# A change to a kernel

A Trainium2 kernel in raw Bass. Each change is traced through the code before it is run; then its result is given, and at the end why.

## The inputs

From the reference program:

~~~python
kernel_name = 'mk_gps_d2_gnn_r8_1b6e70'
~~~

The reference program's inputs, by name, type and shape:

~~~text
x: float32 [2500, 256]
src: int32 [42500]
dst: int32 [42500]
edge_type_8: int32 [42500]
L0_gnn_basis: float32 [4, 256, 256]
L0_gnn_comp: float32 [8, 4]
L0_gnn_loop_weight: float32 [256, 256]
L0_gnn_bias_param: float32 [256]
L0_mix_Wqkv: float32 [768, 256]
L0_mix_bqkv: float32 [768]
L0_mix_Wproj: float32 [256, 256]
L0_mix_bproj: float32 [256]
L0_mix_temperature: float32 [1, 8, 1, 1]
L0_ffn_gate_w: float32 [256, 8]
L0_ffn_gate_b: float32 [8]
L0_ffn_W1: float32 [8, 256, 512]
L0_ffn_b1: float32 [8, 512]
L0_ffn_W2: float32 [8, 512, 256]
L0_ffn_b2: float32 [8, 256]
L1_gnn_W: float32 [8, 256, 64]
L1_gnn_a: float32 [8, 128]
L1_gnn_Wo: float32 [512, 256]
L1_gnn_bo: float32 [256]
L1_mix_Wq: float32 [256, 256]
L1_mix_Wkv: float32 [512, 256]
L1_mix_Wproj: float32 [256, 256]
L1_mix_bproj: float32 [256]
L1_ffn_Wr: float32 [256, 8]
L1_ffn_br: float32 [8]
L1_ffn_W1: float32 [8, 256, 256]
L1_ffn_b1: float32 [8, 256]
L1_ffn_g1: float32 [8, 256]
L1_ffn_be1: float32 [8, 256]
L1_ffn_m1: float32 [8, 256]
L1_ffn_v1: float32 [8, 256]
L1_ffn_W2: float32 [8, 256, 256]
L1_ffn_b2: float32 [8, 256]
L1_ffn_g2: float32 [8, 256]
L1_ffn_be2: float32 [8, 256]
L1_ffn_m2: float32 [8, 256]
L1_ffn_v2: float32 [8, 256]
L1_ffn_Wo: float32 [8, 256, 256]
L1_ffn_bo: float32 [8, 256]
~~~

## The kernel

This version passes the check below. Parts that the changes do not touch are left out, as marked.

~~~python
from contextlib import ExitStack, contextmanager
import concourse.bass as bass
from concourse import mybir
F32 = mybir.dt.float32
F16 = mybir.dt.float16
I32 = mybir.dt.int32
ALU = mybir.AluOpType
ACT = mybir.ActivationFunctionType
AX = mybir.AxisListType.X
ds = bass.ds
P = 128
N = 2500
T = -(-N // P)
NP = T * P
LAST = N - (T - 1) * P
D = 256
K = D // P
E = 42500
EP, EC = 125, 340
# ... lines 20 to 23 left out
CW = CB + CB % 2
H = 8
DH = D // H
SUP = 2
# ... lines 28 to 39 left out
        self.eng, self.sem, self.base, self.k = eng, sem, 0, 0
# ... lines 41 to 53 left out
        self.base, self.k = start + n * per, 0
# ... lines 55 to 59 left out
def tensors(nc, ctx):
    def sb(name, shape, dt=F32):
        return ctx.enter_context(nc.sbuf_tensor(name, shape, dt))
    def ps(name, shape, dt=F32):
        return ctx.enter_context(nc.psum_tensor(name, shape, dt))
    sems = []
    def sem(name):
        sems.append(nc.alloc_semaphore(name))
        return sems[-1]
    @ctx.callback
    def _():
        nc.clear_and_free_semaphores(sems)
        nc.all_engine_barrier()
    return sb, ps, sem
def layernorm_stats(dve, link, st, stats, mean, var, taken=False):
# ... lines 75 to 84 left out
    link(dve.scalar_tensor_tensor(out=s[:, :, 3], in0=s[:, :, 0], scalar=0.25, in1=s[:, :, 0], op0=ALU.mult, op1=ALU.mult))
# ... lines 86 to 88 left out
        sb, ps, sem = tensors(nc, ctx)
# ... lines 90 to 109 left out
        base = sb("base", [P, T])
# ... lines 111 to 113 left out
        p_t = ps("p_c", [P, 2, D])
# ... lines 115 to 119 left out
        dv = sem("dv")
        counted = sem("counted")
        prefixed = sem("prefixed")
        block = ctx.enter_context(nc.Block())
        NCONST = 18
        @block.sync
        def _(sp):
            sp.dma_start(st.x[:, 0:(T - 1) * D].rearrange("p (t d) -> p t d", d=D),
                         io["x"][0:(T - 1) * P, :].rearrange("(t p) d -> p t d", p=P)).then_inc(x_in, 16)
            sp.wait_ge(x_cleared, 1)
            sp.dma_start(st.x[0:LAST, (T - 1) * D:T * D], io["x"][(T - 1) * P:N, :]).then_inc(x_in, 16)
            sp.wait_ge(x_in, 32)
# ... lines 132 to 209 left out
        def _(pe):
            pe.wait_ge(consts, NCONST)
            pe.wait_ge(counted, 1)
            pe.matmul(p_t[:, 0, 0:T], ones[0:EP, :], tcount[:, :], start=True, stop=True)
            pe.matmul(p_t[0:EP, 1, 0:T], upper[0:EP, 0:EP], tcount[:, :], start=True, stop=True).then_inc(prefixed, 1)
def front0(nc, io, st):
    with ExitStack() as ctx:
        sb, ps, sem = tensors(nc, ctx)
# ... lines 218 to 224 left out
        stats = sb("stats", [P, T * 6])
        mean = sb("mean", [P, T])
        rstd = sb("rstd", [P, T])
        sd = sb("sd", [P, T])
        xn = sb("xn", [P, 2, D])
        xT = sb("xT", [P, 2, D])
# ... lines 231 to 242 left out
        p_t = ps("p_t", [P, 2, 512])
# ... lines 244 to 247 left out
        w_in = sem("w_in")
        dv = sem("dv1")
        var_ready = sem("var_ready")
        sd_ready = sem("sd_ready")
# ... lines 252 to 255 left out
        xn_ready = sem("xn_ready")
        transposed = sem("transposed")
        xT_ready = sem("xT_ready")
# ... lines 259 to 269 left out
        block = ctx.enter_context(nc.Block())
# ... lines 271 to 317 left out
            def norm(t, u):
                dve.wait_ge(transposed, t + 1)
                dve.tensor_scalar(xn[:, u], st.x[:, ds(t * D, D)], mean[:, ds(t, 1)], rstd[:, ds(t, 1)],
                                  ALU.subtract, ALU.mult).then_inc(xn_ready, 1)
# ... lines 322 to 434 left out
BATCH = 4
# ... lines 436 to 443 left out
CH = FQ // P + 1
BL = T // 4
def mix0_and_gather(nc, io, st):
    RING = 6
    BF16 = mybir.dt.bfloat16
    with ExitStack() as ctx:
        sb, ps, sem = tensors(nc, ctx)
        rows = sb("rows", [P, RING, BATCH, D])
# ... lines 452 to 460 left out
        qT = sb("qT0", [P, 2, 2, 4 * P], BF16)
        ident_b = sb("ident_b", [P, P], BF16)
        turn_b = sb("turn_b", [3 * DH, 2 * DH], BF16)
        sel = sb("sel", [3 * DH + 1, CH + 1, P], BF16)
# ... lines 465 to 471 left out
        p_y = ps("p_y", [P, 512])
        p_qT = ps("p_qT", [P, 2, 512], BF16)
        dv = sem("dv2")
# ... lines 475 to 495 left out
        y_used = sem("y_used")
# ... lines 497 to 500 left out
        block = ctx.enter_context(nc.Block())
# ... lines 502 to 513 left out
        def _(pool):
            for s in range(NBATCH):
                r = s % RING
                if s >= RING:
                    pool.wait_ge(agg_done, GR * (s - RING + 1))
                for j in range(BATCH):
                    at = s * BATCH + j
                    pool.indirect_dma_start(rows[:, r, j], None, st.h_rows,
                                            bass.IndirectOffsetOnAxis(ap=st.row_rel[:, at:at + 1], axis=0)).then_inc(gathered[r], 16)
# ... lines 523 to 679 left out
        def _(act):
            def spread_keys(n):
# ... lines 682 to 686 left out
                src = kx[:, n % 3].rearrange("p i t c -> p (i t) c")
# ... lines 688 to 738 left out
        def _(pe):
# ... lines 740 to 781 left out
            def choose(q, c, i):
# ... lines 783 to 791 left out
                pe.matmul(p_sel[:, i], sel[:, c], qT[0:3 * DH + 1, q % 2, i], start=True, stop=True).then_inc(sel_ready, 1)
# ... lines 793 to 803 left out
            def turn_y(q):
                pe.wait_ge(y_copied, q + 1)
                if q:
                    pe.wait_ge(y_used, q)
# ... lines 808 to 840 left out
def out0(nc, io, st):
    NO = 4
    with ExitStack() as ctx:
        sb, ps, sem = tensors(nc, ctx)
# ... lines 845 to 849 left out
        p_t = ps("p_t0", [P, 2, 512])
        p_o = ps("p_o0", [P, NO, 512])
        w_in = sem("w_in0")
        dv = sem("dv3")
# ... lines 854 to 858 left out
        block = ctx.enter_context(nc.Block())
        @block.sync
        def _(sp):
            sp.dma_start(w_p[:, :, :], io["wproj0"].rearrange("(k p) o -> p k o", p=P)).then_inc(w_in, 16)
            sp.dma_start(b_a[:, :], io["L0_mix_bproj"].partition_broadcast(P)).then_inc(w_in, 16)
            sp.dma_start(b_b[:, :], io["L0_gnn_bias_param"].partition_broadcast(P)).then_inc(w_in, 16)
        @block.vector
        def _(dve):
# ... lines 867 to 881 left out
            dve.wait_ge(dv, link.base + link.k)
        @block.scalar
        def _(act):
            mixed = st.qk[:, 0:H * T * DH].rearrange("p (h t e) -> p h t e", h=H, t=T)
            def gather(t):
                if t >= 3:
                    act.wait_ge(transposed, t - 2)
                nc.scalar.copy(a[:, t % 3].rearrange("p (h e) -> p h e", h=H), mixed[:, :, t]).then_inc(a_ready, 1)
            gather(0)
            gather(1)
            for t in range(T):
# ... lines 893 to 897 left out
                nc.scalar.copy(aT[:, t % 2], p_t[:, t % 2, 0:D]).then_inc(aT_ready, 1)
        @block.tensor
        def _(pe):
            def turn(t):
                pe.wait_ge(a_ready, t + 1)
                if t >= 2:
                    pe.wait_ge(aT_ready, t - 1)
                for k in range(K):
                    last = pe.transpose(p_t[:, t % 2, k * P:(k + 1) * P], a[:, t % 3, k * P:(k + 1) * P], st.ident[:, :])
                last.then_inc(transposed, 1)
            turn(0)
            pe.wait_ge(w_in, 48)
            for t in range(T):
                if t + 1 < T:
                    turn(t + 1)
                pe.wait_ge(aT_ready, t + 1)
                if t >= NO:
                    pe.wait_ge(o_used, t - NO + 1)
                for k in range(K):
# ... lines 917 to 1043 stand in the diff
NBLK = T // BT
NCH = 2 * T
NBM = (2 * NP + NE * (P - 1)) // P
def route0(nc, io, st):
    with ExitStack() as ctx:
        sb, ps, sem = tensors(nc, ctx)
        mean = sb("mean_m", [P, T])
        sd = sb("sd_m", [P, T])
        rstd = sb("rstd_m", [P, T])
        xn = sb("xn_m", [P, T * D])
        xT = sb("xT_m", [P, 2, 2 * D])
        w_g = sb("w_g_m", [P, K, NE])
        b_g = sb("b_g_m", [P, NE])
        lg = sb("lg_m", [P, T, NE])
        top = sb("top_m", [P, T])
        cand = sb("cand_m", [P, T, NE])
        rest = sb("rest_m", [P, T, NE])
        prob = sb("prob_m", [P, T, NE])
        sel = sb("sel_m", [P, 2, T, NE])
        weight = sb("weight_m", [P, 2, T])
        order = sb("order_m", [P, NE])
# ... lines 1065 to 1076 left out
        base = sb("base_m", [P, NE])
# ... lines 1078 to 1088 left out
        after = sb("after_m", [1, NBM, NE])
        owner = sb("owner_m", [1, NBM])
        p_t = ps("p_t_m", [P, 2, 512])
        p_g = ps("p_g_m", [P, 512])
# ... lines 1093 to 1095 left out
        w_in = sem("w_in_m")
        dv = sem("dv_m")
# ... lines 1098 to 1101 left out
        var_ready = sem("var_ready_m")
        sd_ready = sem("sd_ready_m")
        xn_ready = sem("xn_ready_m")
        transposed = sem("transposed_m")
        xT_ready = sem("xT_ready_m")
        gated = sem("gated_m")
        lg_ready = sem("lg_ready_m")
        ex_ready = sem("ex_ready_m")
# ... lines 1110 to 1113 left out
        block = ctx.enter_context(nc.Block())
# ... lines 1115 to 1118 left out
        def _(sp):
            sp.dma_start(w_g[:, :, :], io["L0_ffn_gate_w"].rearrange("(k p) o -> p k o", p=P)).then_inc(w_in, 16)
            sp.dma_start(b_g[:, :], io["L0_ffn_gate_b"].partition_broadcast(P)).then_inc(w_in, 16)
            sp.dma_start(st.x_acc[0:NP, :].rearrange("(t p) d -> p t d", p=P),
                         st.x[:, :].rearrange("p (t d) -> p t d", d=D)).then_inc(x_kept, 16)
            sp.dma_start(st.x_acc[NP:NP + P, :], st.x[:, 0:D]).then_inc(x_kept, 16)
            for g in range(T // BT):
                sp.wait_ge(xn_ready, BT * (g + 1))
                sp.dma_start(st.xn_table[g * BT * P:(g + 1) * BT * P, :].rearrange("(t p) d -> p t d", p=P),
                             xn[:, g * BT * D:(g + 1) * BT * D].rearrange("p (t d) -> p t d", d=D)).then_inc(xn_kept, 16)
            sp.wait_ge(x_kept, 32)
            sp.wait_ge(xn_kept, 16 * (T // BT))
        @block.gpsimd
        def _(pool):
            pool.iota(order[:, :], pattern=[[-1, NE]], base=NE, channel_multiplier=0,
                      allow_small_or_imprecise_dtypes=True).then_inc(consts, 1)
            pool.iota(token[:, :, :], pattern=[[0, 2], [P, T]], base=1, channel_multiplier=1,
                      allow_small_or_imprecise_dtypes=True).then_inc(consts, 1)
            pool.iota(block_n[:, :], pattern=[[1, NBM]], base=0, channel_multiplier=0,
                      allow_small_or_imprecise_dtypes=True).then_inc(consts, 1)
            pool.iota(spare[:, :], pattern=[[0, 1]], base=NP + 1, channel_multiplier=1,
                      allow_small_or_imprecise_dtypes=True).then_inc(consts, 1)
# ... lines 1141 to 1145 left out
            pool.affine_select(out=upper[:, :], in_=upper[:, :], compare_op=ALU.is_gt, fill=0.0,
                               base=0, pattern=[[1, P]], channel_multiplier=-1).then_inc(consts, 1)
            pool.memset(keep[:, :].rearrange("p (e c) -> p e c", e=NE)[:, :, 0:1], 0.0).then_inc(consts, 1)
        @block.vector
        def _(dve):
            link = Link(dve, dv)
            layernorm_stats(dve, link, st, st.stats, mean, sd, taken=True)
            dve.sem_inc(var_ready, 1)
            dve.wait_ge(sd_ready, 1)
            link(dve.reciprocal(rstd[:, :], sd[:, :]))
            for t in range(T):
                dve.tensor_scalar(xn[:, t * D:(t + 1) * D], st.x[:, t * D:(t + 1) * D], mean[:, t:t + 1], rstd[:, t:t + 1],
                                  ALU.subtract, ALU.mult).then_inc(xn_ready, 1)
            dve.wait_ge(w_in, 32)
            dve.wait_ge(gated, T)
            wide = [P, T, NE]
# ... lines 1162 to 1165 left out
            dve.sem_inc(lg_ready, 1)
            dve.wait_ge(ex_ready, 1)
# ... lines 1168 to 1171 left out
            left = prob
            for n in range(2):
# ... lines 1174 to 1178 left out
                if n == 0:
                    link(dve.scalar_tensor_tensor(out=rest[:, :, :], in0=sel[:, 0], scalar=-4.0, in1=prob[:, :, :],
                                                  op0=ALU.mult, op1=ALU.add))
                    left = rest
# ... lines 1183 to 1228 left out
        def _(act):
            act.wait_ge(var_ready, 1)
            nc.scalar.activation(sd[:, :], sd[:, :], ACT.Sqrt).then_inc(sd_ready, 1)
            for q in range(T // 2):
                act.wait_ge(transposed, q + 1)
                if q > 1:
                    act.wait_ge(gated, 2 * (q - 1))
                nc.scalar.copy(xT[:, q % 2], p_t[:, q % 2]).then_inc(xT_ready, 1)
            act.wait_ge(lg_ready, 1)
            nc.scalar.activation(lg[:, :, :], lg[:, :, :], ACT.Exp).then_inc(ex_ready, 1)
        @block.tensor
        def _(pe):
            def turn(q):
                pe.wait_ge(xn_ready, 2 * q + 2)
                if q > 1:
                    pe.wait_ge(xT_ready, q - 1)
                for k in range(2 * K):
                    last = pe.transpose(p_t[:, q % 2, k * P:(k + 1) * P], xn[:, q * 2 * D + k * P:q * 2 * D + (k + 1) * P], st.ident[:, :])
                last.then_inc(transposed, 1)
            def gate(q):
# ... lines 1249 to 1275 left out
        def _(sp):
            for e in range(NE):
                sp.dma_start(st.w1[:, e * K * HID0:(e + 1) * K * HID0].rearrange("p (k o) -> p k o", k=K),
                             io["L0_ffn_W1"][e].rearrange("(k p) o -> p k o", p=P)).then_inc(st.moe_w_in, 16)
                sp.dma_start(st.w2[:, e * HS * D:(e + 1) * HS * D].rearrange("p (k o) -> p k o", k=HS),
                             io["L0_ffn_W2"][e].rearrange("(k p) o -> p k o", p=P)).then_inc(st.moe_w_in, 16)
            sp.dma_start(st.b1_all[:, :], io["moe_b1"]).then_inc(st.moe_w_in, 16)
            sp.dma_start(st.b2_all[:, :], io["L0_ffn_b2"].rearrange("e d -> (e d)").partition_broadcast(P)).then_inc(st.moe_w_in, 16)
def moe0(nc, io, st):
    RX = 6
    RY = 3
    with ExitStack() as ctx:
        sb, ps, sem = tensors(nc, ctx)
        xg = sb("xg", [P, RX, D])
        xT = sb("xT_g", [P, 2, D])
# ... lines 1291 to 1296 left out
        p_t = ps("p_tg", [P, 2, 512])
        p_y = ps("p_yg", [P, 2, 512])
        gathered = [sem(f"gathered_x{r}") for r in range(RX)]
        x_turned = sem("x_turned")
        xT_ready = sem("xT_ready_g")
# ... lines 1302 to 1305 left out
        y_ready = sem("y_ready_g")
# ... lines 1307 to 1310 left out
        block = ctx.enter_context(nc.Block())
# ... lines 1312 to 1331 left out
        def _(sp):
            sp.wait_ge(scattered, 16 * NBM)
            sp.dma_start(st.x[:, :].rearrange("p (t d) -> p t d", d=D),
                         st.x_acc[0:NP, :].rearrange("(t p) d -> p t d", p=P)).then_inc(x_back, 16)
            sp.wait_ge(x_back, 16)
# ... lines 1337 to 1359 left out
            def take_x(k):
                act.wait_ge(x_turned, k + 1)
                if k > 1:
                    act.wait_ge(h_ready, k - 1)
                nc.scalar.copy(xT[:, k % 2], p_x[:, k % 2, 0:D]).then_inc(xT_ready, 1)
# ... lines 1365 to 1432 left out
        sb, ps, sem = tensors(nc, ctx)
        stats = sb("stats1", [P, T * 6])
        mean = sb("mean1", [P, T])
        sd = sb("sd1", [P, T])
        rstd = sb("rstd1", [P, T])
        xn = sb("xn1", [P, 2, D])
        xT = sb("xT1", [P, 2, D])
# ... lines 1440 to 1460 left out
        p_t = ps("p_t1", [P, 2, 512])
# ... lines 1462 to 1465 left out
        w_in = sem("w_in1")
        dv = sem("dv_front1")
        var_ready = sem("var_ready1")
        sd_ready = sem("sd_ready1")
        wa_ready = sem("wa_ready1")
        xn_ready = sem("xn_ready1")
        transposed = sem("transposed1")
        xT_ready = sem("xT_ready1")
# ... lines 1474 to 1496 left out
        block = ctx.enter_context(nc.Block())
# ... lines 1498 to 1518 left out
        def _(pool):
            pool.memset(st.acc[:, :], 0.0).then_inc(acc_cleared, 1)
            pool.wait_ge(acc_cleared, 1)
# ... lines 1522 to 1528 left out
            def norm(t):
                if t >= 2:
                    dve.wait_ge(transposed, t - 1)
                dve.tensor_scalar(xn[:, t % 2], st.x[:, t * D:(t + 1) * D], mean[:, t:t + 1], rstd[:, t:t + 1],
                                  ALU.subtract, ALU.mult).then_inc(xn_ready, 1)
# ... lines 1534 to 1624 left out
            def take_x(t):
                act.wait_ge(transposed, t + 1)
                if t >= 2:
                    act.wait_ge(h_ready, t - 1)
                nc.scalar.copy(xT[:, t % 2], p_t[:, t % 2, 0:D]).then_inc(xT_ready, 1)
# ... lines 1630 to 1649 left out
            def turn(t):
                pe.wait_ge(xn_ready, t + 1)
                if t >= 2:
                    pe.wait_ge(xT_ready, t - 1)
                for k in range(K):
                    last = pe.transpose(p_t[:, t % 2, k * P:(k + 1) * P], xn[:, t % 2, k * P:(k + 1) * P], st.ident[:, :])
                last.then_inc(transposed, 1)
# ... lines 1657 to 1696 left out
def segment_bound(nc, io, st):
    RING = 3
    with ExitStack() as ctx:
        sb, ps, sem = tensors(nc, ctx)
        rows = sb("rows_z", [P, RING, SUP, H])
# ... lines 1702 to 1712 left out
        dv = sem("dv_z")
        sum_ready = sem("sum_ready")
        ln_ready = sem("ln_ready")
        block = ctx.enter_context(nc.Block())
# ... lines 1717 to 1730 left out
        def _(dve):
# ... lines 1732 to 1738 left out
            wide = dve.value_load(st.wide_flag[0:1, 0:1], min_val=0, max_val=1)
# ... lines 1740 to 1763 left out
        def _(act):
            wide = act.value_load(st.wide_flag[0:1, 0:1], min_val=0, max_val=1)
            with act.If(wide > 0):
                act.wait_ge(sum_ready, 1)
                nc.scalar.activation(zsum[:, :], zsum[:, :], ACT.Ln).then_inc(ln_ready, 1)
        @block.tensor
        def _(pe):
            wide = pe.value_load(st.wide_flag[0:1, 0:1], min_val=0, max_val=1)
# ... lines 1772 to 1782 left out
def attend(nc, io, st):
    RING = 6
# ... lines 1785 to 1789 left out
    with ExitStack() as ctx:
        sb, ps, sem = tensors(nc, ctx)
        rows = sb("rows_g", [P, RING, BATCH, ROW1])
# ... lines 1793 to 1802 left out
        dv = sem("dv_g")
# ... lines 1804 to 1811 left out
        ex_ready = sem("ex_ready_g")
# ... lines 1813 to 1816 left out
        block = ctx.enter_context(nc.Block())
        @block.gpsimd
        def _(pool):
            for s in range(NBATCH):
                r = s % RING
                if s >= RING:
                    pool.wait_ge(agg_done, GR * (s - RING + 1))
                for j in range(BATCH):
                    at = s * BATCH + j
                    pool.indirect_dma_start(rows[:, r, j], None, st.g_table,
                                            bass.IndirectOffsetOnAxis(ap=st.row_src[:, at:at + 1], axis=0)).then_inc(gathered[r], 16)
        @block.sync
        def _(sp):
            for s in range(NBATCH):
                if s >= NR:
                    sp.wait_ge(ohT_ready, s - NR + 1)
                sp.dma_start(where[:, s % NR], st.d_table[s * BATCH:(s + 1) * BATCH, :].partition_broadcast(P)).then_inc(where_in[s % NR], 16)
        @block.vector
        def _(dve):
# ... lines 1836 to 1868 left out
            dve.tensor_tensor(parts[:, :, 2], s3, parts[:, :, 1], ALU.subtract).then_inc(split, 1)
# ... lines 1870 to 1886 left out
        def _(act):
            def one_hot(s):
                for j in range(BATCH):
                    at = s * BATCH + j
# ... lines 1891 to 1895 left out
                nc.scalar.activation(oh[:, s % RING], away[:, s % 2], ACT.Relu, bias=one[:, 0:1], scale=-1.0).then_inc(oh_ready, 1)
# ... lines 1897 to 1909 left out
            for s in range(NBATCH):
                act.wait_ge(score_ready, s + 1)
                nc.scalar.activation(rows[:, s % RING, :, HF:], score[:, s % 2], ACT.Exp)
                nc.scalar.activation(p_n[:, s % NR, EX:EX + BATCH * H].rearrange("p (j h) -> p j h", j=BATCH), score[:, s % 2],
                                     ACT.Exp).then_inc(ex_ready, 1)
# ... lines 1915 to 1950 left out
def out1(nc, io, st):
    with ExitStack() as ctx:
        sb, ps, sem = tensors(nc, ctx)
# ... lines 1954 to 1961 left out
        at = sb("at", [P, 2, D])
# ... lines 1963 to 1965 left out
        p_t = ps("p_to", [P, 2, 512])
# ... lines 1967 to 1969 left out
        w_in = sem("w_ino")
        dv = sem("dvo")
# ... lines 1972 to 1983 left out
        block = ctx.enter_context(nc.Block())
        @block.sync
        def _(sp):
            sp.dma_start(w_o[:, :, :], io["L1_gnn_Wo"].rearrange("(k p) o -> p k o", p=P)).then_inc(w_in, 16)
# ... lines 1988 to 1993 stand in the diff
            link = Link(dve, dv)
            acc = st.acc[:, :].rearrange("p (t r) -> p t r", t=T)
            link(dve.tensor_scalar(den[:, :, :], acc[:, :, HF:], 1e-30, None, ALU.max))
            link(dve.reciprocal(den[:, :, :], den[:, :, :]))
# ... lines 1998 to 2052 left out
            dve.wait_ge(dv, link.base + link.k)
        @block.scalar
        def _(act):
            def take_on(t):
# ... lines 2057 to 2059 left out
                nc.scalar.copy(onT[:, t % 2], p_t[:, t % 2]).then_inc(onT_ready, 1)
            def take_at(t):
# ... lines 2062 to 2064 left out
                nc.scalar.copy(atT[:, t % 2], p_s[:, t % 2, 0:D]).then_inc(atT_ready, 1)
            take_on(0)
            take_at(0)
            for t in range(T + 1):
# ... lines 2069 to 2071 left out
                if t >= 1:
                    act.wait_ge(e_asked, t)
                    nc.scalar.activation(yn[:, (t - 1) % 2], yn[:, (t - 1) % 2], ACT.Exp).then_inc(e_ready, 1)
        @block.tensor
        def _(pe):
# ... lines 2077 to 2102 left out
            for t in range(T):
# ... lines 2104 to 2112 left out
                if t + 1 < T:
                    turn_at(t + 1)
                pe.wait_ge(atT_ready, t + 1)
                for k in range(K):
# ... lines 2117 to 2145 stand in the diff
        h1_ready = sem("h1_ready")
        p2_ready = sem("p2_ready")
# ... lines 2148 to 2174 stand in the diff
                link(dve.reciprocal(v, v))
                link(dve.tensor_tensor(g, g, v, ALU.mult))
# ... lines 2177 to 2183 stand in the diff
                if m:
                    dve.wait_ge(y_used, m)
                for j in range(BT):
                    tile = (n // NE) * BT + j
                    r = rows(n, j)
                    out = st.x[0:r, tile * D:(tile + 1) * D]
                    last = dve.tensor_tensor(out, out, p_y[0:r, m % 2, j], ALU.add)
# ... lines 2191 to 2219 stand in the diff
                    act.wait_ge(p1_ready, K * n + s + 1)
                    nc.scalar.activation(h1[:, n % 2, s, 0:cols(n)], p_1[:, s, 0:cols(n)], ACT.Relu, bias=par["b1"][:, c:c + 1],
                                         scale=par["g1"][:, c:c + 1]).then_inc(h1_ready, 1)
            def relu2(n):
                if n > 1:
                    act.wait_ge(y_ready, sum_of(n - 2) + 1)
                for s in range(K):
                    c = (n % NE) * K + s
# ... lines 2228 to 2251 stand in the diff
                    for k in range(K):
                        last = pe.matmul(p_1[:, s, 0:cols(n)], st.f1[:, e, k, s * P:(s + 1) * P], st.xnT[:, k, at:at + cols(n)],
                                         start=k == 0, stop=k == K - 1)
                    last.then_inc(p1_ready, 1)
# ... lines 2256 to 2261 stand in the diff
                    for k in range(K):
                        last = pe.matmul(p_2[:, s, 0:cols(n)], st.f2[:, e, k, s * P:(s + 1) * P], h1[:, n % 2, k, 0:cols(n)],
                                         start=k == 0, stop=k == K - 1)
# ... lines 2265 to 2279 stand in the diff
                    r = rows(n, j)
# ... lines 2281 to 2307 stand in the diff
        def sb(name, shape, dt=F32):
            return ctx.enter_context(nc.sbuf_tensor(name, shape, dt))
        st.x = sb("x", [P, T * D])
        st.ident = sb("ident", [P, P])
        st.iota = sb("iota", [P, P])
        st.rowmask = sb("rowmask", [P, 1])
        st.stats = sb("x_stats", [P, T * 6])
        st.row_rel = sb("row_rel", [P, NSLOT], I32)
        st.row_src = sb("row_src", [P, NSLOT + 2 * SUP], I32)
        st.dloc = sb("dloc", [P, NSLOT + 2 * SUP])
        st.tile_of = sb("tile_of", [1, NSUP + 2], I32)
        st.h_table = nc.dram_tensor("h_table", (NP, R * D), F32).ap()
        st.h_rows = st.h_table.rearrange("n (r d) -> (n r) d", r=R)
        with ExitStack() as layer0:
            st.qk = layer0.enter_context(nc.sbuf_tensor("qk", [P, 2 * H * T * DH], F32))[:, :]
            st.v1 = layer0.enter_context(nc.sbuf_tensor("v1", [P, H * T * (DH + 1)], F32))[:, :]
# ... lines 2324 to 2335 left out
        st.moe_w_in = ctx.enter_context(nc.semaphore("moe_w_in"))
        st.xn_table = nc.dram_tensor("xn_table", (NP, D), F32).ap()
        st.x_acc = nc.dram_tensor("x_acc", (NP + P, D), F32).ap()
        with ExitStack() as moe:
            st.w1 = moe.enter_context(nc.sbuf_tensor("w1", [P, NE * K * HID0], F32))
            st.w2 = moe.enter_context(nc.sbuf_tensor("w2", [P, NE * HS * D], F32))
            st.b1_all = moe.enter_context(nc.sbuf_tensor("b1_all", [P, NE * HS], F32))
            st.b2_all = moe.enter_context(nc.sbuf_tensor("b2_all", [P, NE * D], F32))
            st.from_tok = moe.enter_context(nc.sbuf_tensor("from_tok", [P, NBM], I32))
            st.to_tok = moe.enter_context(nc.sbuf_tensor("to_tok", [P, NBM], I32))
            st.slot_w = moe.enter_context(nc.sbuf_tensor("slot_w", [P, NBM], F32))
            st.block_e = moe.enter_context(nc.sbuf_tensor("block_e", [1, NBM], I32))
# ... lines 2348 to 2355 stand in the diff
        with ExitStack() as gat:
            st.s_all = gat.enter_context(nc.sbuf_tensor("s_all", [P, T * 2 * H], F32))
            st.s_max = gat.enter_context(nc.sbuf_tensor("s_max", [P, H], F32))
            st.s_unit = gat.enter_context(nc.sbuf_tensor("s_unit", [P, H], F32))
# ... lines 2360 to 2379 stand in the diff
    from concourse import mybir as _mybir
    from concourse.bass_utils import run_bass_kernel_spmd as _run
    arrays = {name: _np.asarray(a) for name, a in inputs.items()}
    arrays["wqkv0"] = arrays.pop("L0_mix_Wqkv").T
# ... lines 2384 to 2393 left out
    io, fed = {}, {}
# ... lines 2395 to 2397 left out
        io[name] = nc.dram_tensor(f"in_{name}", a.shape, _mybir.dt.from_np(a.dtype), kind="ExternalInput").ap()
# ... lines 2399 to 2402 left out
~~~

## The check

Each version is built for the chip and then run in the instruction-level simulator with its race detector on. The run must end, and the outputs must be finite and agree with the reference within bounds. A version can fail by a data race, a semaphore race, a deadlock, NaN or inf, wrong values, a read of memory that it has not written, or a refusal by the build. The simulator fills memory that was never written with NaN and refuses most reads of bytes that still belong to an earlier tile.

## Change 1, to the kernel above

~~~diff
--- before.py
+++ after.py
@@ -917,127 +917,6 @@
                     last = pe.matmul(p_o[:, t % NO, 0:D], aT[:, t % 2, k * P:(k + 1) * P], w_p[:, k], start=k == 0, stop=k == K - 1)
                 last.then_inc(o_ready, 1)
 NE = 8
-def normalise_and_route(nc, io, st, gate, bias, top2, tag):
-    with ExitStack() as ctx:
-        sb, ps, sem = tensors(nc, ctx)
-        mean = sb("mean" + tag, [P, T])
-        sd = sb("sd" + tag, [P, T])
-        rstd = sb("rstd" + tag, [P, T])
-        xn = sb("xn" + tag, [P, 2, D])
-        xT = sb("xT" + tag, [P, 2, D])
-        w_g = sb("w_g" + tag, [P, K, NE])
-        b_g = sb("b_g" + tag, [P, NE])
-        lg = sb("lg" + tag, [P, T, NE])
-        top = sb("top" + tag, [P, T])
-        cand = sb("cand" + tag, [P, T, NE])
-        rest = sb("rest" + tag, [P, T, NE])
-        sel = sb("sel" + tag, [P, 2, T, NE])
-        order = sb("order" + tag, [P, NE])
-        p_t = ps("p_t" + tag, [P, 2, 512])
-        p_g = ps("p_g" + tag, [P, 2, 512])
-        w_in = sem("w_in" + tag)
-        dv = sem("dv" + tag)
-        ordered = sem("ordered" + tag)
-        var_ready = sem("var_ready" + tag)
-        sd_ready = sem("sd_ready" + tag)
-        xn_ready = sem("xn_ready" + tag)
-        transposed = sem("transposed" + tag)
-        xT_ready = sem("xT_ready" + tag)
-        g_ready = sem("g_ready" + tag)
-        g_used = sem("g_used" + tag)
-        lg_ready = sem("lg_ready" + tag)
-        ex_ready = sem("ex_ready" + tag)
-        block = ctx.enter_context(nc.Block())
-        @block.sync
-        def _(sp):
-            sp.dma_start(w_g[:, :, :], io[gate].rearrange("(k p) o -> p k o", p=P)).then_inc(w_in, 16)
-            sp.dma_start(b_g[:, :], io[bias].partition_broadcast(P)).then_inc(w_in, 16)
-        @block.gpsimd
-        def _(pool):
-            pool.iota(order[:, :], pattern=[[-1, NE]], base=NE, channel_multiplier=0,
-                      allow_small_or_imprecise_dtypes=True).then_inc(ordered, 1)
-        @block.vector
-        def _(dve):
-            link = Link(dve, dv)
-            layernorm_stats(dve, link, st, st.stats, mean, sd, taken=True)
-            dve.sem_inc(var_ready, 1)
-            dve.wait_ge(sd_ready, 1)
-            link(dve.reciprocal(rstd[:, :], sd[:, :]))
-            dve.wait_ge(w_in, 32)
-            dve.sem_inc(g_used, 2)
-            def norm(t, u):
-                dve.wait_ge(transposed, t + 1)
-                dve.tensor_scalar(xn[:, u], st.x[:, ds(t * D, D)], mean[:, ds(t, 1)], rstd[:, ds(t, 1)],
-                                  ALU.subtract, ALU.mult).then_inc(xn_ready, 1)
-            def take(t, u):
-                dve.wait_ge(g_ready, t + 1)
-                dve.tensor_tensor(lg[:, :, :].rearrange("p t e -> p (t e)")[:, ds(t * NE, NE)], p_g[:, u, 0:NE],
-                                  b_g[:, :], ALU.add).then_inc(g_used, 1)
-            norm(0, 0)
-            norm(1, 1)
-            with dve.Fori(0, T // 2 - 1) as i:
-                for u in range(2):
-                    norm(2 * i + 2 + u, u)
-                    take(2 * i + u, u)
-            for u in range(2):
-                take(T - 2 + u, u)
-            dve.wait_ge(g_used, T + 2)
-            wide = [P, T, NE]
-            link(dve.tensor_reduce(top[:, :], lg[:, :, :], AX, ALU.max))
-            link(dve.tensor_tensor(lg[:, :, :], lg[:, :, :], top[:, :].unsqueeze(2).broadcast_to(wide), ALU.subtract))
-            dve.sem_inc(lg_ready, 1)
-            dve.wait_ge(ex_ready, 1)
-            link(dve.tensor_reduce(top[:, :], lg[:, :, :], AX, ALU.add))
-            link(dve.reciprocal(top[:, :], top[:, :]))
-            cw = st.cw[:, :].rearrange("p (t e) -> p t e", e=NE)
-            link(dve.tensor_tensor(cw, lg[:, :, :], top[:, :].unsqueeze(2).broadcast_to(wide), ALU.mult))
-            if top2:
-                dve.wait_ge(ordered, 1)
-                left = cw
-                for n in range(2):
-                    link(dve.tensor_reduce(top[:, :], left, AX, ALU.max))
-                    link(dve.tensor_tensor(cand[:, :, :], left, top[:, :].unsqueeze(2).broadcast_to(wide), ALU.is_ge))
-                    link(dve.tensor_tensor(cand[:, :, :], cand[:, :, :], order[:, :].unsqueeze(1).broadcast_to(wide), ALU.mult))
-                    link(dve.tensor_reduce(top[:, :], cand[:, :, :], AX, ALU.max))
-                    link(dve.tensor_tensor(sel[:, n], cand[:, :, :], top[:, :].unsqueeze(2).broadcast_to(wide), ALU.is_equal))
-                    if n == 0:
-                        link(dve.scalar_tensor_tensor(out=rest[:, :, :], in0=sel[:, 0], scalar=-4.0, in1=cw, op0=ALU.mult, op1=ALU.add))
-                        left = rest[:, :, :]
-                link(dve.tensor_tensor(sel[:, 0], sel[:, 0], sel[:, 1], ALU.add))
-                link(dve.tensor_tensor(cw, cw, sel[:, 0], ALU.mult))
-        @block.scalar
-        def _(act):
-            act.wait_ge(var_ready, 1)
-            nc.scalar.activation(sd[:, :], sd[:, :], ACT.Sqrt).then_inc(sd_ready, 1)
-            act.sem_inc(xT_ready, 2)
-            with act.Fori(0, T // 2) as i:
-                for u in range(2):
-                    t = 2 * i + u
-                    act.wait_ge(transposed, t + 3)
-                    act.wait_ge(g_used, t + 1)
-                    nc.scalar.copy(xT[:, u], p_t[:, u, 0:D])
-                    nc.scalar.copy(st.xnT[:, :, ds(t * P, P)], p_t[:, u, 0:D].rearrange("p (k n) -> p k n", k=K)).then_inc(xT_ready, 1)
-            act.wait_ge(lg_ready, 1)
-            nc.scalar.activation(lg[:, :, :], lg[:, :, :], ACT.Exp).then_inc(ex_ready, 1)
-        @block.tensor
-        def _(pe):
-            pe.sem_inc(transposed, 2)
-            pe.wait_ge(w_in, 32)
-            with pe.Fori(0, T // 2) as i:
-                for u in range(2):
-                    t = 2 * i + u
-                    pe.wait_ge(xn_ready, t + 1)
-                    pe.wait_ge(xT_ready, t + 1)
-                    for k in range(K):
-                        last = pe.transpose(p_t[:, u, k * P:(k + 1) * P], xn[:, u, k * P:(k + 1) * P], st.ident[:, :])
-                    last.then_inc(transposed, 1)
-                for u in range(2):
-                    t = 2 * i + u
-                    pe.wait_ge(xT_ready, t + 3)
-                    pe.wait_ge(g_used, t + 1)
-                    for k in range(K):
-                        last = pe.matmul(p_g[:, u, 0:NE], xT[:, u, k * P:(k + 1) * P], w_g[:, k], start=k == 0, stop=k == K - 1)
-                    last.then_inc(g_ready, 1)
 HID0 = 512
 HS = HID0 // P
 BT = 4
@@ -1988,6 +1867,14 @@
             sp.dma_start(w_p[:, :, :], io["wproj1"].rearrange("(k p) o -> p k o", p=P)).then_inc(w_in, 16)
             sp.dma_start(b_o[:, :], io["L1_gnn_bo"].partition_broadcast(P)).then_inc(w_in, 16)
             sp.dma_start(b_p[:, :], io["L1_mix_bproj"].partition_broadcast(P)).then_inc(w_in, 16)
+            sp.dma_start(st.w_g[:, :, :], io["L1_ffn_Wr"].rearrange("(k p) o -> p k o", p=P)).then_inc(st.par_in, 16)
+            sp.dma_start(st.b_g[:, :], io["L1_ffn_br"].partition_broadcast(P)).then_inc(st.par_in, 16)
+            sp.dma_start(st.bo[:, :], io["L1_ffn_bo"]).then_inc(st.par_in, 16)
+            for n in PARS:
+                sp.dma_start(st.par[n][:, :], io["ffn_" + n]).then_inc(st.par_in, 16)
+            for e in range(NE):
+                for w, name in ((st.f1, "L1_ffn_W1"), (st.f2, "L1_ffn_W2"), (st.f3, "L1_ffn_Wo")):
+                    sp.dma_start(w[:, e], io[name][e].rearrange("(k p) o -> p k o", p=P)).then_inc(st.ffn_w_in[e], 16)
             sp.wait_ge(w_in, 64)
         @block.vector
         def _(dve):
@@ -2117,29 +2004,38 @@
                     last = pe.matmul(p_o[:, t % 2, D:], atT[:, t % 2, k * P:(k + 1) * P], w_p[:, k], start=k == 0, stop=k == K - 1)
                 last.then_inc(o_ready, 1)
 BN_EPS = 1e-3
-def load_ffn1(nc, io, st):
-    with nc.Block() as block:
-        @block.sync
-        def _(sp):
-            for e in range(NE):
-                for w, name in ((st.f1, "L1_ffn_W1"), (st.f2, "L1_ffn_W2"), (st.f3, "L1_ffn_Wo")):
-                    sp.dma_start(w[:, e], io[name][e].rearrange("(k p) o -> p k o", p=P)).then_inc(st.ffn_w_in, 16)
+PARS = ("b1", "g1", "be1", "m1", "v1", "b2", "g2", "be2", "m2", "v2")
 def ffn1(nc, io, st):
     with ExitStack() as ctx:
         sb, ps, sem = tensors(nc, ctx)
-        par = {n: sb("par_" + n, [P, NE * K]) for n in ("b1", "g1", "be1", "m1", "v1", "b2", "g2", "be2", "m2", "v2")}
-        bo = sb("bo_f", [NE, D])
+        par = st.par
+        mean = sb("mean_f", [P, T])
+        sd = sb("sd_f", [P, T])
+        rstd = sb("rstd_f", [P, T])
+        xn = sb("xn_f", [P, 2, D])
+        lg = sb("lg_f", [P, 2, BT, NE])
+        top = sb("top_f", [P, 2, BT])
+        cw = sb("cw_f", [P, T * NE])
         cwT = sb("cwT_f", [NE, NP])
         h1 = sb("h1_f", [P, 2, K, BT * P])
         h2 = sb("h2_f", [P, 2, K, BT * P])
         p_1 = ps("p_1f", [P, K, 512])
         p_2 = ps("p_2f", [P, K, 512])
         p_y = ps("p_yf", [P, 2, BT, D])
-        b_in = sem("b_in_f")
         dv = sem("dv_ffn")
+        var_ready = sem("var_ready_f")
+        sd_ready = sem("sd_ready_f")
         eps_added = sem("eps_added")
         roots = sem("roots")
         folded = sem("folded")
+        xn_ready = sem("xn_ready_f")
+        turned = sem("turned_f")
+        xT_ready = sem("xT_ready_f")
+        gated = sem("gated_f")
+        gates_taken = sem("gates_taken_f")
+        lg_ready = sem("lg_ready_f")
+        ex_ready = sem("ex_ready_f")
+        cw_ready = sem("cw_ready_f")
         cw_turned = sem("cw_turned_f")
         cwT_ready = sem("cwT_ready_f")
         p1_ready = sem("p1_ready")
@@ -2148,27 +2044,66 @@
         h2_ready = sem("h2_ready")
         y_ready = sem("y_ready_f")
         y_used = sem("y_used_f")
+        y_end = sem("y_end_f")
+        x_end = sem("x_end_f")
+        x_out = sem("x_out")
         block = ctx.enter_context(nc.Block())
         STEPS = NBLK * NE
+        TURN = range(1, BT + 1)
+        GATE = BT + 1
+        BACK = NE - 1
         def cols(n):
             return min(BT * P, N - (n // NE) * BT * P)
         def rows(n, j):
             return min(P, cols(n) - j * P)
         def sum_of(n):
             return (NE + 1) * (n // NE) + 1 + n % NE
+        def coming(n):
+            return n // NE + 1 if n // NE + 1 < NBLK else None
         @block.sync
         def _(sp):
-            for n, t in par.items():
-                sp.dma_start(t[:, :], io["ffn_" + n]).then_inc(b_in, 16)
-            sp.dma_start(bo[:, :], io["L1_ffn_bo"]).then_inc(b_in, 16)
-            sp.wait_ge(b_in, 16 * 11)
+            for g in range(NBLK - 1):
+                sp.wait_ge(y_used, (NE + 1) * (g + 1))
+                sp.dma_start(io["out"][g * BT * P:(g + 1) * BT * P, :].rearrange("(t p) d -> p t d", p=P),
+                             st.x[:, g * BT * D:(g + 1) * BT * D].rearrange("p (t d) -> p t d", d=D)).then_inc(x_out, 16)
+            for j in range(BT):
+                t = (NBLK - 1) * BT + j
+                r = rows(STEPS - 1, j)
+                sp.wait_ge(x_end, j + 1)
+                sp.dma_start(io["out"][t * P:t * P + r, :], st.x[0:r, t * D:(t + 1) * D]).then_inc(x_out, 16)
+            sp.wait_ge(x_out, 16 * (NBLK - 1 + BT))
         @block.vector
         def _(dve):
             link = Link(dve, dv)
-            dve.wait_ge(b_in, 16 * 11)
+            layernorm_stats(dve, link, st, st.stats, mean, sd, taken=True)
+            dve.sem_inc(var_ready, 1)
+            def norm(t):
+                if t >= 2:
+                    dve.wait_ge(turned, t - 1)
+                dve.tensor_scalar(xn[:, t % 2], st.x[:, t * D:(t + 1) * D], mean[:, t:t + 1], rstd[:, t:t + 1],
+                                  ALU.subtract, ALU.mult).then_inc(xn_ready, 1)
+            def route(g):
+                wide = [P, BT, NE]
+                x, m = lg[:, g % 2], top[:, g % 2]
+                dve.wait_ge(gated, g + 1)
+                b = st.b_g[:, :].unsqueeze(1).broadcast_to(wide)
+                link(dve.tensor_tensor(x, p_2[:, 1, 0:BT * NE].rearrange("p (t e) -> p t e", e=NE), b, ALU.add))
+                dve.sem_inc(gates_taken, 1)
+                link(dve.tensor_reduce(m, x, AX, ALU.max))
+                dve.tensor_tensor(x, x, m.unsqueeze(2).broadcast_to(wide), ALU.subtract).then_inc(lg_ready, 1)
+                dve.wait_ge(ex_ready, g + 1)
+                link(dve.tensor_reduce(m, x, AX, ALU.add))
+                link(dve.reciprocal(m, m))
+                dve.tensor_tensor(cw[:, g * BT * NE:(g + 1) * BT * NE].rearrange("p (t e) -> p t e", e=NE), x,
+                                  m.unsqueeze(2).broadcast_to(wide), ALU.mult).then_inc(cw_ready, 1)
+            dve.wait_ge(st.par_in, 16 * (len(PARS) + 3))
             for n in "12":
                 link(dve.tensor_scalar(par["v" + n][:, :], par["v" + n][:, :], BN_EPS, None, ALU.add))
             dve.sem_inc(eps_added, 1)
+            dve.wait_ge(sd_ready, 1)
+            link(dve.reciprocal(rstd[:, :], sd[:, :]))
+            for t in range(BT):
+                norm(t)
             dve.wait_ge(roots, 2)
             for n in "12":
                 v, g, b, m, be = (par[s + n][:, :] for s in ("v", "g", "b", "m", "be"))
@@ -2177,7 +2112,8 @@
                 link(dve.tensor_tensor(b, b, m, ALU.subtract))
                 link(dve.tensor_tensor(b, b, g, ALU.mult))
                 link(dve.tensor_tensor(b, b, be, ALU.add))
-            dve.sem_inc(folded, 1)
+                dve.sem_inc(folded, 1)
+            route(0)
             def add_bias(n):
                 m = sum_of(n) - 1
                 dve.wait_ge(y_ready, m + 1)
@@ -2191,29 +2127,50 @@
                 last.then_inc(y_used, 1)
             def add_expert(n):
                 m = sum_of(n)
-                dve.wait_ge(y_ready, m + 1)
+                if n < STEPS - 1:
+                    dve.wait_ge(y_ready, m + 1)
                 dve.wait_ge(y_used, m)
+                dve.wait_ge(cw_ready, n // NE + 1)
                 for j in range(BT):
                     tile = (n // NE) * BT + j
                     r = rows(n, j)
                     c = tile * NE + n % NE
                     out = st.x[0:r, tile * D:(tile + 1) * D]
-                    last = dve.scalar_tensor_tensor(out=out, in0=p_y[0:r, m % 2, j], scalar=st.cw[0:r, c:c + 1],
+                    if n == STEPS - 1:
+                        dve.wait_ge(y_end, j // 2 + 1)
+                    last = dve.scalar_tensor_tensor(out=out, in0=p_y[0:r, m % 2, j], scalar=cw[0:r, c:c + 1],
                                                     in1=out, op0=ALU.mult, op1=ALU.add)
-                last.then_inc(y_used, 1)
+                    if n == STEPS - 1:
+                        last.then_inc(x_end, 1)
+                if n < STEPS - 1:
+                    last.then_inc(y_used, 1)
             for n in range(STEPS):
                 if n % NE == 0:
                     add_bias(n)
+                g = coming(n)
+                if g and n % NE < BT:
+                    norm(g * BT + n % NE)
+                if g and n % NE == GATE:
+                    route(g)
                 add_expert(n)
         @block.scalar
         def _(act):
+            act.wait_ge(var_ready, 1)
+            nc.scalar.activation(sd[:, :], sd[:, :], ACT.Sqrt).then_inc(sd_ready, 1)
             act.wait_ge(eps_added, 1)
             for n in "12":
                 nc.scalar.activation(par["v" + n][:, :], par["v" + n][:, :], ACT.Sqrt).then_inc(roots, 1)
-            for g in range(NBLK):
+            def take_x(t):
+                act.wait_ge(turned, t + 1)
+                src = p_y[:, t // 2, 2 * (t % 2)] if t < BT else p_2[:, 0, 0:D]
+                nc.scalar.copy(st.xnT[:, :, t * P:(t + 1) * P], src.rearrange("p (k n) -> p k n", k=K)).then_inc(xT_ready, 1)
+            def exponents(g):
+                act.wait_ge(lg_ready, g + 1)
+                nc.scalar.activation(lg[:, g % 2], lg[:, g % 2], ACT.Exp).then_inc(ex_ready, 1)
+            def take_cw(g):
                 act.wait_ge(cw_turned, g + 1)
-                nc.scalar.copy(cwT[:, g * BT * P:(g + 1) * BT * P], p_2[0:NE, g % 2]).then_inc(cwT_ready, 1)
-            act.wait_ge(folded, 1)
+                src = p_2[0:NE, 1, :] if g else p_y[0:NE, 1, 0:2].rearrange("e a d -> e (a d)")
+                nc.scalar.copy(cwT[:, g * BT * P:(g + 1) * BT * P], src).then_inc(cwT_ready, 1)
             def relu1(n):
                 for s in range(K):
                     c = (n % NE) * K + s
@@ -2228,24 +2185,53 @@
                     act.wait_ge(p2_ready, K * n + s + 1)
                     nc.scalar.activation(h2[:, n % 2, s, 0:cols(n)], p_2[:, s, 0:cols(n)], ACT.Relu, bias=par["b2"][:, c:c + 1],
                                          scale=par["g2"][:, c:c + 1]).then_inc(h2_ready, 1)
+            for t in range(BT):
+                take_x(t)
+            act.wait_ge(folded, 2)
             relu1(0)
+            exponents(0)
             for n in range(STEPS):
                 relu2(n)
                 if n + 1 < STEPS:
                     relu1(n + 1)
+                if n == 0:
+                    take_cw(0)
+                g = coming(n)
+                if g and n % NE in TURN:
+                    take_x(g * BT + n % NE - 1)
+                if g and n % NE == GATE:
+                    exponents(g)
+                if g and n % NE == BACK:
+                    take_cw(g)
         @block.tensor
         def _(pe):
-            for g in range(NBLK):
-                if g > 1:
-                    pe.wait_ge(cwT_ready, g - 1)
+            def turn(t):
+                out = p_y[:, t // 2, 2 * (t % 2)] if t < BT else p_2[:, 0, 0:D]
+                pe.wait_ge(xn_ready, t + 1)
+                for k in range(K):
+                    last = pe.transpose(out[:, k * P:(k + 1) * P], xn[:, t % 2, k * P:(k + 1) * P], st.ident[:, :])
+                last.then_inc(turned, 1)
+            def gates(g):
+                pe.wait_ge(xT_ready, BT * (g + 1))
+                for j in range(BT):
+                    t = g * BT + j
+                    for k in range(K):
+                        last = pe.matmul(p_2[:, 1, j * NE:(j + 1) * NE], st.xnT[:, k, t * P:(t + 1) * P], st.w_g[:, k],
+                                         start=k == 0, stop=k == K - 1)
+                last.then_inc(gated, 1)
+            def turn_cw(g):
+                out = p_2[0:NE, 1, :] if g else p_y[0:NE, 1, 0:2].rearrange("e a d -> e (a d)")
+                pe.wait_ge(cw_ready, g + 1)
                 for j in range(BT):
                     c = (g * BT + j) * NE
-                    last = pe.transpose(p_2[0:NE, g % 2, j * P:(j + 1) * P], st.cw[:, c:c + NE], st.ident[:, :])
+                    last = pe.transpose(out[:, j * P:(j + 1) * P], cw[:, c:c + NE], st.ident[:, :])
                 last.then_inc(cw_turned, 1)
-            pe.wait_ge(b_in, 16 * 11)
-            pe.wait_ge(st.ffn_w_in, 16 * 3 * NE)
             def first(n):
                 e, at = n % NE, (n // NE) * BT * P
+                if e == 0:
+                    pe.wait_ge(xT_ready, BT * (n // NE + 1))
+                if n < NE:
+                    pe.wait_ge(st.ffn_w_in[e], 16 * 3)
                 for s in range(K):
                     if n:
                         pe.wait_ge(h1_ready, K * (n - 1) + s + 1)
@@ -2256,6 +2242,16 @@
             def second(n):
                 e = n % NE
                 pe.wait_ge(h1_ready, K * (n + 1))
+                if n == 0:
+                    pe.wait_ge(gates_taken, 1)
+                else:
+                    g = coming(n - 1)
+                    if g and (n - 1) % NE in TURN:
+                        pe.wait_ge(xT_ready, g * BT + (n - 1) % NE)
+                    if g and (n - 1) % NE == GATE:
+                        pe.wait_ge(gates_taken, g + 1)
+                    if g and (n - 1) % NE == BACK:
+                        pe.wait_ge(cwT_ready, g + 1)
                 for s in range(K):
                     if n:
                         pe.wait_ge(h2_ready, K * (n - 1) + s + 1)
@@ -2265,15 +2261,23 @@
                     last.then_inc(p2_ready, 1)
             def bias(n):
                 m = sum_of(n) - 1
+                pe.wait_ge(cwT_ready, n // NE + 1)
                 if m > 1:
                     pe.wait_ge(y_used, m - 1)
                 for j in range(BT):
                     r, at = rows(n, j), ((n // NE) * BT + j) * P
-                    last = pe.matmul(p_y[0:r, m % 2, j], cwT[:, at:at + r], bo[:, :], start=True, stop=True)
+                    last = pe.matmul(p_y[0:r, m % 2, j], cwT[:, at:at + r], st.bo[:, :], start=True, stop=True)
                 last.then_inc(y_ready, 1)
             def third(n):
                 m = sum_of(n)
                 pe.wait_ge(h2_ready, K * (n + 1))
+                g = coming(n)
+                if g and n % NE in TURN:
+                    turn(g * BT + n % NE - 1)
+                if g and n % NE == GATE:
+                    gates(g)
+                if g and n % NE == BACK:
+                    turn_cw(g)
                 if m > 1:
                     pe.wait_ge(y_used, m - 1)
                 for j in range(BT):
@@ -2281,27 +2285,24 @@
                     for s in range(K):
                         last = pe.matmul(p_y[0:r, m % 2, j], h2[:, n % 2, s, j * P:j * P + r], st.f3[:, n % NE, s],
                                          start=s == 0, stop=s == K - 1)
-                last.then_inc(y_ready, 1)
+                    if n == STEPS - 1 and j % 2:
+                        last.then_inc(y_end, 1)
+                if n < STEPS - 1:
+                    last.then_inc(y_ready, 1)
+            pe.wait_ge(st.par_in, 16 * (len(PARS) + 3))
+            for t in range(BT):
+                turn(t)
             first(0)
-            pe.wait_ge(cwT_ready, NBLK)
+            gates(0)
             for n in range(STEPS):
                 second(n)
                 if n + 1 < STEPS:
                     first(n + 1)
+                if n == 0:
+                    turn_cw(0)
                 if n % NE == 0:
                     bias(n)
                 third(n)
-def finish(nc, io, st):
-    with ExitStack() as ctx:
-        _, _, sem = tensors(nc, ctx)
-        x_out = sem("x_out")
-        block = ctx.enter_context(nc.Block())
-        @block.sync
-        def _(sp):
-            sp.dma_start(io["out"][0:(T - 1) * P, :].rearrange("(t p) d -> p t d", p=P),
-                         st.x[:, 0:(T - 1) * D].rearrange("p (t d) -> p t d", d=D)).then_inc(x_out, 16)
-            sp.dma_start(io["out"][(T - 1) * P:N, :], st.x[0:LAST, (T - 1) * D:T * D]).then_inc(x_out, 16)
-            sp.wait_ge(x_out, 32)
 def program(nc, io):
     with ExitStack() as ctx:
         st = Store()
@@ -2348,8 +2349,6 @@
             load_moe0(nc, io, st)
             route0(nc, io, st)
             moe0(nc, io, st)
-        st.cw = sb("cw", [P, T * NE])
-        st.xnT = sb("xnT", [P, K, NP])
         st.g_table = nc.dram_tensor("g_table", (NP, ROW1), F32).ap()
         st.d_table = nc.dram_tensor("d_table", (NSLOT, P), mybir.dt.bfloat16).ap()
         st.z_table = nc.dram_tensor("z_table", (NP, H), F32).ap()
@@ -2360,20 +2359,25 @@
             st.wide_flag = gat.enter_context(nc.sbuf_tensor("wide_flag", [P, 1], I32))
             st.cb = gat.enter_context(nc.sbuf_tensor("cb", [P, 2, P + 4], F32))
             st.qT = gat.enter_context(nc.sbuf_tensor("qT", [P, T * D], F32))
+            st.xnT = st.qT[:, :].rearrange("p (k n) -> p k n", k=K)
             st.iota_p = gat.enter_context(nc.sbuf_tensor("iota_p", [P, 1], F32))
             st.acc = gat.enter_context(nc.sbuf_tensor("acc", [P, T * ROW1], F32))
             front1(nc, io, st)
             segment_bound(nc, io, st)
             attend(nc, io, st)
+            def gat_sb(name, shape):
+                return gat.enter_context(nc.sbuf_tensor(name, shape, F32))
+            st.ffn_w_in = [gat.enter_context(nc.semaphore(f"ffn_w_in{e}")) for e in range(NE)]
+            st.par_in = gat.enter_context(nc.semaphore("par_in"))
+            st.par = {n: gat_sb("par_" + n, [P, NE * K]) for n in PARS}
+            st.w_g = gat_sb("w_g_f", [P, K, NE])
+            st.b_g = gat_sb("b_g_f", [P, NE])
+            st.bo = gat_sb("bo_f", [NE, D])
+            st.f1 = gat_sb("f1", [P, NE, K, D])
+            st.f2 = gat_sb("f2", [P, NE, K, D])
+            st.f3 = gat_sb("f3", [P, NE, K, D])
             out1(nc, io, st)
-        st.ffn_w_in = ctx.enter_context(nc.semaphore("ffn_w_in"))
-        st.f1 = sb("f1", [P, NE, K, D])
-        st.f2 = sb("f2", [P, NE, K, D])
-        st.f3 = sb("f3", [P, NE, K, D])
-        load_ffn1(nc, io, st)
-        normalise_and_route(nc, io, st, "L1_ffn_Wr", "L1_ffn_br", False, "_f")
-        ffn1(nc, io, st)
-        finish(nc, io, st)
+            ffn1(nc, io, st)
 def kernel(**inputs):
     import numpy as _np
     import concourse.bacc as _bacc
~~~

### Trace

1. Hunks in order.
 - `normalise_and_route` goes.
 - out1's sync queue gains 13 DMAs on `st.par_in` and 24 on `st.ffn_w_in[e]`.
 - `load_ffn1` goes. `ffn1` gains norm/route buffers (`xn`, `lg`, `top`, `cw`) and semaphores, with p_1 (2 banks), p_2 (2) and p_y (4) unchanged.
 - Sync now stores output per block. DVE gains `norm` and `route`; `folded` now reaches 2; the last step uses `y_end`/`x_end`.
 - ACT gains `take_x`, `exponents`, `take_cw`. PE gains `turn`, `gates`, `turn_cw`, borrowing p_y and p_2 banks.
 - `finish` goes. `st.cw` goes, `st.xnT` becomes a view of `st.qT`, and the weights move into `gat`.

2. Sizes. T=20, BT=4, NBLK=5, NE=8, STEPS=40. `st.qT` is [P, 5120] and K*NP = 2*2560 = 5120, so the view fits. Is qT still wanted when xnT is first written? The writer is `take_x` in ffn1, and out1 ends with `nc.all_engine_barrier()` in its callback. Printed reads of xnT all lie in ffn1. SBUF: f1..f3 take 49152 bytes, qT 20480, x 20480, acc roughly 42 KB, h1+h2 16384, cwT 10240. The known parts come to about 158 KB against roughly 208 KB. out1's own tensors are partly unseen, but two removed long-lived buffers make the earlier phases smaller.

3. Loads. Does `par_in` count to `16 * (len(PARS) + 3)` = 208? w_g, b_g, bo and ten parameters make 13 DMAs, 208. DVE and PE both wait for it; ACT reaches the parameters behind `eps_added` and `folded`. `ffn_w_in[e]` gets three DMAs and `first(n)` for n<8 waits 48, the full total, so partial completions cannot satisfy it; `second` and `third` of that expert follow on the same queue. out1 still waits only for its own four DMAs (64), and the others may stay in flight since their buffers outlive out1.

4. Prologue on PE. `turn(0..3)` writes p_y slots at `[t // 2, 2 * (t % 2)]`: a slot is 4 KiB, so these are banks 4, 5, 6, 7, one each. ACT reading bank 4 never meets PE on bank 5. `norm(2)` waits `turned` ≥ 1 before reusing xn slot 0. `first(0)` waits `xT_ready` ≥ 4, so all four banks are drained before anything else is placed there. `gates(0)` fills `p_2[:, 1, 0:32]`; each of the four groups finishes before the next `start`, and the Trainium skill's PSUM page says a first matmul clears bits, not data. No group is left open.

5. Is there a cycle in the prologue? DVE: stats, parameter epsilon, reciprocal, norms 0..3, `roots` 2, fold, `route(0)`. ACT: sd root, two parameter roots, take_x 0..3, `folded` 2, `relu1(0)`, `exponents(0)`. PE: turns, first(0), gates(0), second(0). `norm(3)` needs turned 2, needing only xn_ready 2. relu1(0) needs first(0), which needs xT_ready 4 from ACT before the folded wait. route(0) needs gated 1, already issued, then ex_ready from ACT after relu1(0). The chain runs forward.

6. n=0. `second(0)` waits `gates_taken` ≥ 1 before overwriting p_2[:,1]. That increment is `dve.sem_inc` after a `link(...)`; Link's body is left out, but `layernorm_stats(...)` followed by `dve.sem_inc(var_ready, 1)` in route0 needs the same completion meaning. `turn_cw(0)` waits cw_ready 1 and writes p_y[0:8, 1, 0:2], 512 floats, bank 6. ACT reaches take_cw(0) after relu2(0) and relu1(1), both fed by second(0) and first(1), which PE issued earlier. `bias(0)` waits cwT_ready 1, uses slot 0; `third(0)` (m=1) then overwrites bank 6 after that same wait. Ordered.

7. Middle trip, n=1..7. third(1): h2_ready ≥ 4 proves relu2(1) has read p_2[:,0], then `turn(4)` writes there, needing xn_ready 5 from `norm(4)` at DVE's n=0. ACT take_x(4) runs after relu1(2); second(2) waits `xT_ready` ≥ 4+1 = 5. At n=4 turn(7), and second(5) waits 8. At n=5 gates(1) waits xT_ready 8 and writes p_2[:,1] after h2_ready 12; second(6) waits gates_taken 2. ACT exponents(1) follows relu1(6), and first(6) precedes third(5), so DVE's route(1) is fed before add_expert(5). At n=7 turn_cw(1) waits cw_ready 2 and writes p_2[0:8,1]; second(8) waits cwT_ready 2. `first(8)` needs xT_ready 8, long met.

8. Does norm read x after it has been changed? Tiles 4..7 are normalised at n=0..3 and first updated by add_bias(8). xn reuse: norm(6) waits turned 5, given by third(1); DVE at n=2 has already consumed third(1). The statistics come from `st.stats`, as the deleted function took them, so early updates to block 0 do not alter them.

9. h1 and h2 reuse. relu1(n) rewrites slot n%2, read by second(n-2); its p1_ready wait comes from first(n), later on PE, and the TensorE page states that matmuls complete in program order. relu2(n) waits y_ready `sum_of(n - 2) + 1`; for n=39 that is 43, given by third(37). The missing y_ready of step 39 has no waiter there.

10. Last step. sum_of(39) = 36+1+7 = 44, slot 0. third(39) waits y_used 43, so the slot's previous user m=42 is consumed. y_end rises after j=1 and j=3. DVE waits `j // 2 + 1`: for j=0,1 it reads bank 4 while PE may write bank 5; two tiles per bank, so no shared bank. It also waits y_used 44, given by add_expert(38). No y_used is expected afterwards.

11. Output DMAs. Sync waits 9, 18, 27, 36: nine increments per block (one bias, eight experts), the last from that block's add_expert. DVE is FIFO, and that block's x is only read by nobody else afterwards. The four tail tiles wait x_end 1..4, rows 128, 128, 128, 68 (2500-2432). x_out totals 16*(4+4) = 128, matching the wait. All 2500 rows are stored.

12. Operand legality. `route` reads one PSUM input, the broadcast b_g being SBUF; p_2 is not touched by the Pool engine. `src.rearrange("p (k n) -> p k n")` splits a contiguous 256; `"e a d -> e (a d)"` merges contiguous ones. cw for tile 19 covers all partitions, since norm and gates run over 128 rows as before. lg and top alternate by g%2; within route, the unlinked subtract is covered by lg_ready then ex_ready. Nothing there is unwritten.

13. Weighing. No wait lacks its increments and no bank has two engines unordered. The riskiest new access is turning and gating in p_2 between relu2 and the next second; it is closed by `pe.wait_ge(h2_ready, K * (n + 1))` before and the `coming(n - 1)` waits in `second` after. Remaining doubt lies in left-out lines (Link, out1's space). The forecast is that this version passes.

Verdict before the run: it passes the check (chance of passing: 88 in 100).

### Result

The version passed the check. It also gave the right result on a Trainium2 chip.

## Why change 1 passed

A near version failed with a data race:

~~~text
PsumBankConflict: PSUM bank conflict (core 0): DVE READ(p_yf) and the earlier PE WRITE(p_yf) both use PSUM bank 4, partitions 0-31, and nothing orders them: the earlier instruction is PE instruction #6394 and engine DVE is only synchronized with PE instructions through #6392.
Prior Instruction I-35118 :  PE Matmult out=[dt.float32@p_yf_set+256:[[2048, 128], [1, 256]]] in=[dt.float32@f3_set+3840:[[4096, 128], [1, 256]], dt.float32@h2_f_set+1664:[[2048, 128], [1, 128]]] start_tensor_calc=False stop_tensor_calc=True tile_size=(128, 128) tile_position=(0, 0)  update:S[y_end_f]++1
[cut]
~~~

From that version to this one:

~~~diff
--- before.py
+++ after.py
@@ -2138,5 +2138,5 @@
                     out = st.x[0:r, tile * D:(tile + 1) * D]
                     if n == STEPS - 1:
-                        dve.wait_ge(y_end, j + 1)
+                        dve.wait_ge(y_end, j // 2 + 1)
                     last = dve.scalar_tensor_tensor(out=out, in0=p_y[0:r, m % 2, j], scalar=cw[0:r, c:c + 1],
                                                     in1=out, op0=ALU.mult, op1=ALU.add)
@@ -2286,5 +2286,5 @@
                         last = pe.matmul(p_y[0:r, m % 2, j], h2[:, n % 2, s, j * P:j * P + r], st.f3[:, n % NE, s],
                                          start=s == 0, stop=s == K - 1)
-                    if n == STEPS - 1:
+                    if n == STEPS - 1 and j % 2:
                         last.then_inc(y_end, 1)
                 if n < STEPS - 1:
~~~

The easiest place to break was the last step, where DVE drains `p_y` while PE is still filling it. `p_y` is `[P, 2, BT, D]` with D=256 floats, so one tile is 1 KiB and two tiles share a 2 KiB bank. At n=39, m=44, slot 0: tiles j=0,1 lie in bank 4 and j=2,3 in bank 5.

The near version raised `y_end` after every tile and waited `j + 1`, so DVE read j=0 once tile 0 was done. PE #6394, writing at offset +256 (tile j=1), was still unordered: DVE was synchronised only through #6392, and the checker reported bank 4.

The passing lines raise `y_end` only when `j % 2` and wait `j // 2 + 1` (1, 1, 2, 2), so each bank's second matmul group completes before DVE touches that bank. PE may then fill bank 5 while DVE reads bank 4.

The deciding rule comes from the Trainium skill's PSUM page: two engines must not access one bank × quadrant together, even at different columns. The message enforces the same. The passing version also gave the right result on the chip; no chip run of the near version is shown.

The trace in hindsight. Step 10 decided it: "two tiles per bank, so no shared bank", with waits 1, 1, 2, 2 recounted.

Step 2 is false where it offers "two removed long-lived buffers make the earlier phases smaller" as relief for out1's unseen tensors. During out1, `f1`..`f3` add 49152 bytes and the parameters, `w_g`, `b_g` and `bo` 1760, while `cw` and `xnT` release 640 + 20480; out1 grows by 29792 bytes per partition. The successful build settles the space doubt.

Step 6 rested on Link's left-out body, and step 2's figure for `acc` on an unprinted `ROW1`. The pass settles the first for the simulator's ordering.

To carry over. When a change releases PSUM results to another engine tile by tile, count how many tiles share a 2 KiB bank, and check that the wait covers the last matmul into that bank rather than only the tile being read.
